# A change to a kernel

A Trainium2 kernel in raw Bass. Each change is traced through the code before it is run; then its result is given, and at the end why.

## The inputs

From the reference program:

~~~python
kernel_name = 'mk_vit_tower_d1_tok_img768_9ef5e4'
~~~

The reference program's inputs, by name, type and shape:

~~~text
x: float32 [4, 3, 224, 224]
L0_tok_p1_kqv_w: float32 [192, 27]
L0_tok_p1_kqv_b: float32 [192]
L0_tok_p1_proj_w: float32 [64, 64]
L0_tok_p1_proj_b: float32 [64]
L0_tok_p1_n1_g: float32 [27]
L0_tok_p1_n1_b: float32 [27]
L0_tok_p1_n2_g: float32 [64]
L0_tok_p1_n2_b: float32 [64]
L0_tok_p1_m1_w: float32 [64, 64]
L0_tok_p1_m1_b: float32 [64]
L0_tok_p1_m2_w: float32 [64, 64]
L0_tok_p1_m2_b: float32 [64]
L0_tok_p1_w: float32 [32, 64]
L0_tok_p2_kqv_w: float32 [192, 576]
L0_tok_p2_kqv_b: float32 [192]
L0_tok_p2_proj_w: float32 [64, 64]
L0_tok_p2_proj_b: float32 [64]
L0_tok_p2_n1_g: float32 [576]
L0_tok_p2_n1_b: float32 [576]
L0_tok_p2_n2_g: float32 [64]
L0_tok_p2_n2_b: float32 [64]
L0_tok_p2_m1_w: float32 [64, 64]
L0_tok_p2_m1_b: float32 [64]
L0_tok_p2_m2_w: float32 [64, 64]
L0_tok_p2_m2_b: float32 [64]
L0_tok_p2_w: float32 [32, 64]
L0_tok_proj_w: float32 [768, 576]
L0_tok_proj_b: float32 [768]
L0_attn_A: float32 [768, 16]
L0_attn_W_B: float32 [768, 16]
L0_attn_b_B: float32 [16]
L0_attn_W_C: float32 [768, 16]
L0_attn_b_C: float32 [16]
L0_attn_W_D: float32 [768, 1]
L0_attn_b_D: float32 [1]
L0_attn_p_Delta: float32 [768]
L0_ffn_enc_w: float32 [768, 64]
L0_ffn_enc_b: float32 [64]
L0_ffn_sw_w: float32 [64, 8]
L0_ffn_sw_b: float32 [8]
L0_ffn_w1: float32 [8, 768, 64]
L0_ffn_b1: float32 [8, 64]
L0_ffn_w2: float32 [8, 64, 768]
L0_ffn_b2: float32 [8, 768]
~~~

## The kernel

This version passes the check below. Parts that the changes do not touch are left out, as marked.

~~~python
from contextlib import ExitStack
import numpy as np
import concourse.bass as bass
from concourse import mybir
F32 = mybir.dt.float32
BF16 = mybir.dt.bfloat16
ALU = mybir.AluOpType
ACT = mybir.ActivationFunctionType
B = 4
IMG = 224
G = 4
F1 = 27
# ... lines 13 to 16 left out
T = 448
CH = 112
NCH = T // CH
U = 4
R1 = T // IMG
GROWS = IMG // G
# ... lines 23 to 39 left out
def performer1(nc, sem, x, w, c, t1):
    with ExitStack() as ctx:
        def sb(name, shape):
            return ctx.enter_context(nc.sbuf_tensor(name, shape, F32))
        ps = ctx.enter_context(nc.psum_tensor("ps1", [128, 8, 512], F32))
        def bank(k, n=T, rows=128):
            return ps[0:rows, k, 0:n]
        def pair(u):
# ... lines 48 to 52 left out
        def pair_banks(u):
            return ps[:, pair(u):pair(u) + 2, 0:T]
        half = (slice(0, 64), slice(64, 128))
        def at(n):
            return (0, 2, 5)[n % 3] if n < LEAD else 0
        def token_rows(n):
            return ps[0:CH, at(n):at(n) + 2, :].rearrange("p k (c n) -> p k c n", c=2)
        ident = sb("ident", [128, 128])
# ... lines 61 to 103 left out
        kp = sb("kp", [CH, 2, NCH, 128])
        ht = sb("ht", [CH, 2, NCH, 128])
# ... lines 106 to 113 left out
        loads = [(ident, c["ident"]), (bd32, c["bd32"]), (srep, c["srep"]), (cen1, c["cen1"]),
# ... lines 115 to 163 left out
        s_st = [sem("p1_out_stored_even"), sem("p1_out_stored_odd")]
# ... lines 165 to 170 left out
        def _(sp):
# ... lines 172 to 174 left out
            for quad in range(NU1 // U):
                b, j = divmod(quad, J1)
                after(sp, s_cen, U * (quad - 1))
                for g in range(G):
                    for ch in range(3):
                        row = GROWS * g + j * (R1 * U)
                        src = bass.AP(x.tensor, (b * 3 + ch) * (XROWS * XP) + row * XP,
                                      [[XP, 3], [1, 3], [1, R1 * U * XP]])
                        sp.dma_start(xt[32 * g + 9 * ch:32 * g + 9 * ch + 9, quad % 2, :],
                                     src).then_inc(s_x[quad % 2], 16)
        @block.gpsimd
        def _(pool):
# ... lines 187 to 190 left out
            for u in range(NU1):
                b, s = divmod(u, BU1)
                pool.wait_ge(s_ob, u + 1)
                for p in range(2):
                    for gl_ in range(2):
                        row = 1 + GROWS * (2 * p + gl_) + R1 * s
                        dst = bass.AP(t1.tensor, b * (E * T1ROWS * IMG) + row * IMG, [[T1ROWS * IMG, E], [1, T]])
                        pool.dma_start(dst, ob[64 * gl_:64 * gl_ + 64, u % 2, p, :]).then_inc(s_st[u % 2], 16)
            pool.wait_ge(s_zst, 16)
            for par in range(2):
                pool.wait_ge(s_st[par], 64 * (NU1 // 2))
        @block.tensor
        def _(pe):
# ... lines 204 to 220 left out
            def quadrants(u, weights, data):
                for p in range(2):
                    for r in range(2):
                        last = mm(ps[half[r ^ p], pair(u) + p, 0:T], weights[half[r], half[r]],
                                  data[half[r], p, :], start=True, stop=True)
                return last
            def centre(n):
# ... lines 228 to 232 left out
                mm(bank(at(n)), cen1[:, :], rows[:, :, 0:IMG], start=True, stop=True).then_inc(s_cen, 1)
            def variance(n):
                pe.wait_ge(s_sq, n + 1)
                mm(bank(at(n) + 1), mean27[:, :], sq[:, n % 2, :], start=True, stop=True).then_inc(s_var, 1)
            def k_form(n):
                pe.wait_ge(s_h, n + 1)
                mm(bank(at(n)), gkq[:, 0, :], h[:, n % HR, :], start=True, stop=True).then_inc(s_gk, 1)
            def tokens(n):
                pe.wait_ge(s_hu, n + 1)
                for ch in range(NCH):
                    cs = slice(ch * CH, ch * CH + CH)
                    o = ps[0:CH, at(n) + ch // 2, 256 * (ch % 2):256 * (ch % 2) + 256]
# ... lines 245 to 247 left out
            def keys(n):
# ... lines 249 to 251 left out
                for ch in range(NCH):
                    last = mm(bank(7, 128), kp[:, n % 2, ch, :], ht[:, n % 2, ch, :],
                              start=(n % BU1 == 0 and ch == 0), stop=(n % BU1 == BU1 - 1 and ch == NCH - 1))
# ... lines 255 to 276 left out
            def y_product(u):
# ... lines 278 to 282 left out
                for p in range(2):
                    mm(bank(pair(u) + p), myb[half[p], b % 2, p], qpn[half[p], u % 3, :], start=True, stop=False)
                for p in range(2):
                    last = mm(bank(pair(u) + p), wvyb[half[p], p], h[half[p], u % HR, :], start=False, stop=True)
# ... lines 287 to 368 left out
        def _(act):
# ... lines 370 to 373 left out
            def key_features(n):
                act.wait_ge(s_tok, n + 1)
                fn(kp[:, n % 2].rearrange("p (k c) n -> p k c n", k=2), token_rows(n)[:, :, :, 0:128],
# ... lines 377 to 383 left out
            def y_deviation(u):
                act.wait_ge(s_var2, u + 1)
                fn(rs2[:, u % 2, 0, :], bank(pair(u)), ACT.Ln, bias=eps64[:, :]).then_inc(s_ln2, 1)
                for r in range(2):
                    fn(rs2[half[1 - r], u % 2, 1, :], ps[half[r], pair(u) + 1, 0:T], ACT.Ln,
# ... lines 389 to 394 left out
            for n in range(SLOTS + 1):
# ... lines 396 to 398 left out
                if n < NU1:
                    act.wait_ge(s_cen, n + 1)
                    fn(sq[:, n % 2, :], bank(at(n)), ACT.Square).then_inc(s_sq, 1)
                    act.wait_ge(s_var, n + 1)
                    fn(rs[:, n % 2, :], bank(at(n) + 1), ACT.Ln, bias=eps1[:, :]).then_inc(s_ln, 1)
# ... lines 404 to 430 left out
        def _(dve):
# ... lines 432 to 434 left out
            def spread(a):
                return a.unsqueeze(1).to_broadcast([128, 2, 64])
# ... lines 437 to 460 left out
            cp(wki[:, 128:256], ident[:, :]).then_inc(s_prep, 1)
            for dst, lo in ((wki[:, 0:128].rearrange("p (g m) -> p g m", g=4), 0), (wwq[:, :, :], 32)):
                tt(dst, ps[:, 4, lo:lo + 32].unsqueeze(1).to_broadcast([128, 4, 32]),
# ... lines 464 to 468 left out
            def centred_scaled(n):
                dve.wait_ge(s_rs, n + 1)
                tt(h[:, n % HR, :], bank(at(n)), rs[:, n % 2, :], ALU.mult).then_inc(s_h, 1)
            def k_form(n):
                dve.wait_ge(s_gk, n + 1)
                tt(hu[:, n % 2, :], bank(at(n)), h[:, n % HR, :], ALU.mult).then_inc(s_hu, 1)
# ... lines 475 to 485 left out
            def out_sum(u):
                dve.wait_ge(s_o, u + 1)
                after(dve, s_st[u % 2], 64 * (u // 2))
# ... lines 489 to 548 left out
BP = BU // 2
NP = NU // 2
RV = BP + 6
RQ = RV // 2
# ... lines 553 to 560 left out
def performer2(nc, sem, w, c, t1, t2):
    with ExitStack() as ctx:
        def sb(name, shape):
            return ctx.enter_context(nc.sbuf_tensor(name, shape, F32))
        ps = ctx.enter_context(nc.psum_tensor("ps2", [128, 8, 512], F32))
        def bank(k, n=T, rows=128):
            return ps[0:rows, k, 0:n]
        half = (slice(0, 64), slice(64, 128))
        turned = ps[0:CH, 3:5, :].rearrange("p k (c n) -> p k c n", c=2)
# ... lines 570 to 573 left out
        ident = sb("ident2", [128, 128])
# ... lines 575 to 635 left out
        kp = sb("kp2", [128, T])
        vt = sb("vt2", [CH, NCH, 192])
        vp = sb("v_pairs", [128, RV, T])
# ... lines 639 to 645 left out
        loads = [(ident, c["ident"]), (ones576, c["ones576"]), (sqk, c["sqk"]), (dd64, c["dd64"]),
# ... lines 647 to 654 left out
        s_set = sem("p2_buffers_set")
# ... lines 656 to 663 left out
        s_st = sem("p2_statistics")
# ... lines 665 to 708 left out
        def _(sp):
# ... lines 710 to 733 left out
            sp.wait_ge(s_set, 3)
# ... lines 735 to 739 left out
            for own in half:
                sp.dma_start(wc[own, 1, :], wb[:, 2, :]).then_inc(s_wc, 16)
# ... lines 742 to 749 left out
        def _(pool):
            add = nc.gpsimd.tensor_tensor
            pool.memset(ob[0:64, 0, 0, 0:S2], 0.0).then_inc(s_zero, 1)
            pool.memset(xt[:, :, :, :], 0.0).then_inc(s_set, 1)
            pool.memset(x4[:, :, :, :], 0.0).then_inc(s_set, 1)
# ... lines 755 to 759 left out
            pool.sem_inc(s_set, 1)
# ... lines 761 to 769 left out
            for m in range(NU):
                n = m // 2
                pool.wait_ge(s_x[n % 3], 128 * (n // 3 + 1))
                after(pool, s_st, n - 1)
# ... lines 774 to 777 left out
        def _(pe):
# ... lines 779 to 807 left out
            def statistics(n):
# ... lines 809 to 817 left out
                last.then_inc(s_st, 1)
            def taps(n, o):
                cols = slice(64 * o, 64 * o + 64)
                for j in range(3):
                    for g in range(2):
                        mm(ps[half[g], o, 0:T], wa[:, j, cols],
                           xt[:, 2 * (n % 3) + g, 0:TR2, j:j + 2 * S2 - 1:2], start=(j == 0), stop=False)
                for g in range(2):
                    mm(ps[half[g], o, 0:T], wc[:, 0, cols], x4[:, 2 * (n % 3) + g, :, 0:2 * S2 - 1:2],
# ... lines 827 to 841 left out
                if n % BP == 1:
                    after(pe, s_yw, 3 * (n // BP))
                taps(n, 2)
                for g in range(2):
                    last = last_tap(n, 2, g, g)
                last.then_inc(s_v, 1)
            def logits(n):
                at = (half[1 - n % 2], half[n % 2])
                pe.wait_ge(s_kqn, n + 1)
                after(pe, s_kp, 2 * n)
                after(pe, s_kva, 2 * n)
                for o in range(2):
                    mm(ps[at[o], 5, 0:T], wf2[:, :], kq[:, o, :], start=True, stop=False)
                pe.wait_ge(s_kqs, 2 * (n + 1))
                for o in range(2):
                    last = mm(ps[at[o], 5, 0:T], sqk[:, :], kqs[:, o, :], start=False, stop=True)
                last.then_inc(s_lg, 1)
            def transposes(n):
                own = half[1 - n % 2]
# ... lines 861 to 872 stand in the diff
                for ch in range(NCH):
                    last = mm(ps[:, 5, 448:512], vt[:, ch, 0:128], vt[:, ch, 128:192],
                              start=(ch == 0), stop=(ch == NCH - 1))
                last.then_inc(s_kv, 1)
            def matrix(b):
                pe.wait_ge(s_mw, 2 * (b + 1))
                pe.wait_ge(s_vn, BP * (b + 1))
                mm(bank(2, 129), kvr[:, :, :].rearrange("p a m -> p (a m)"), rr[:, :], start=True, stop=False)
                mm(bank(2, 129), srep[:, :], rows[:, :], start=False, stop=True).then_inc(s_mp, 1)
            def quadrants(q, weights, data, start):
                for p in range(2):
                    for r in range(2):
                        last = mm(ps[half[r ^ p], quad_banks(q) + p, 0:T], weights[half[r], half[r]], data(p, r),
                                  start=start, stop=True)
                return last
            def from_q(q, weights):
                for p in range(2):
                    mm(bank(quad_banks(q) + p), weights[half[p], q // J2 % 2].rearrange("p a m -> p (a m)"),
                       qq[half[p], q % RQ, :], start=True, stop=False)
            def second(stage, q):
                b = q // J2
                at, u = 2 * q % RV, q % 2
# ... lines 895 to 902 left out
                if stage == 1:
                    pe.wait_ge(s_qn, q + 1)
                    from_q(q, ycw)
                    quadrants(q, c64bd, lambda p, r: vp[half[r], at + p, :], False).then_inc(s_yc, 1)
# ... lines 907 to 940 left out
        def _(act):
# ... lines 942 to 948 left out
            def features(n):
                b, i = divmod(n, BP)
                own, other = half[1 - n % 2], half[n % 2]
# ... lines 952 to 957 left out
                fn(kp[own, :], ps[own, 5, 0:T], ACT.Exp, bias=blq[own, n % 2:n % 2 + 1],
                   accum_out=ks[own, b % 2, i // 2:i // 2 + 1]).then_inc(s_kp, 1)
# ... lines 960 to 980 left out
            for n in range(LAST):
                u = n % 2
                if n < NP:
                    act.wait_ge(s_st, n + 1)
# ... lines 985 to 1012 left out
        def _(dve):
# ... lines 1014 to 1021 left out
            tt(wa[:, :, :], wa[:, :, :], ga[:, :].unsqueeze(2).to_broadcast([128, 3, 192]), ALU.mult).then_inc(s_pd, 1)
            tt(wb[:, :, :], wb[:, :, :], gb[:, :].unsqueeze(2).to_broadcast([64, 3, 192]), ALU.mult).then_inc(s_pd, 1)
# ... lines 1024 to 1026 left out
            cp(bvr[:, :], bv[:, :].to_broadcast([64, 128])).then_inc(s_pd, 1)
            dve.wait_ge(s_pd, 4)
            dve.wait_ge(s_pm, 2)
            tt(wa[:, :, :], wa[:, :, :], bank(4, 192).unsqueeze(1).to_broadcast([128, 3, 192]),
               ALU.subtract).then_inc(s_pd, 1)
            tt(wb[:, :, :], wb[:, :, :], bank(4, 192, 64).unsqueeze(1).to_broadcast([64, 3, 192]),
# ... lines 1033 to 1044 left out
            def operands(b):
                dve.wait_ge(s_kva, 2 * BP * (b + 1))
                after(dve, s_mp, b)
                cp(kvr[:, :, :], kvacc[:, b % 2, :].unsqueeze(1).to_broadcast([128, 4, 32])).then_inc(s_mw, 1)
# ... lines 1049 to 1052 left out
            def weights(b):
                dve.wait_ge(s_mp, b + 1)
                ts(kps[:, b % 2:b % 2 + 1], ps[:, 2, 128:129], 1.0 / M, None, ALU.mult).then_inc(s_kps, 1)
                for dst, lo, mask in ((ycw, 64, pm2s), (yw, 0, pm2)):
                    nc.vector.scalar_tensor_tensor(dst[:, b % 2], ps[:, 2, lo:lo + 64].unsqueeze(1)
                                                   .to_broadcast([128, 2, 64]), 1.0 / M, mask[:, :, :], ALU.mult,
# ... lines 1059 to 1061 left out
            def second(stage, q):
# ... lines 1063 to 1080 left out
                if stage == 4:
                    at = 2 * q % RV
                    dve.wait_ge(s_o, q + 1)
                    after(dve, s_t2[u], 64 * (q // 2))
                    nc.vector.scalar_tensor_tensor(ob[:, u], both(q), bo[:, :], vp[:, at:at + 2, :], ALU.add,
                                                   ALU.add).then_inc(s_ob, 1)
            for n in range(LAST):
# ... lines 1088 to 1099 left out
                if n < NP:
# ... lines 1101 to 1104 left out
                    tt(kq[:, :, :], ps[:, 0:2, 0:T], rs[:, u:u + 1, :].to_broadcast([128, 2, T]),
# ... lines 1106 to 1112 left out
                if n < NP:
                    dve.wait_ge(s_v, n + 1)
                    if n >= RV:
                        dve.wait_ge(s_ob, (n - RV) // 2 + 1)
                    tt(vp[:, n % RV, :], bank(2), rs[:, u, :], ALU.mult).then_inc(s_vn, 1)
# ... lines 1118 to 1122 left out
                    after(dve, s_mw, 2 * (b - 1))
                    for g in range(2):
                        kv = ps[half[g], 5, 448 + 32 * g:480 + 32 * g]
                        if r == 0:
                            cp(kvacc[half[g], b % 2, :], kv).then_inc(s_kva, 1)
                        else:
                            dve.wait_ge(s_kva, 2 * (n - 1))
                            tt(kvacc[half[g], b % 2, :], kvacc[half[g], b % 2, :], kv, ALU.add).then_inc(s_kva, 1)
S3 = S2 // 2
L = S3 * S3
TR3 = T // S3
J3 = S3 // TR3
D = 768
DC = D // 128
N = 16
Q = N // 4
NX = 8
NR = 64
MT = NX * NR // 128
# ... lines 1142 to 1147 stand in the diff
CAP = 30.0
def others(n):
    i, k = divmod(n, STEPS)
    return i * (STEPS - len(OWN)) + sum(j not in OWN for j in range(k + 1))
def owned(n):
    return n + 1 - others(n)
def tail(nc, sem, w, c, t2, w1c, xd, dd, bcd, out):
    with ExitStack() as ctx:
        def sb(name, shape, dt=F32):
            return ctx.enter_context(nc.sbuf_tensor(name, shape, dt))
        ps = ctx.enter_context(nc.psum_tensor("ps3", [128, 8, 512], F32))
        def bank(k, n=T, rows=slice(0, 128)):
# ... lines 1160 to 1189 stand in the diff
        wv = sb("w1_or_w2", [128, MT * D])
        b1 = sb("b1", [128, MT])
        dg = sb("dg3", [128, 4 * STEPS, 32])
        x3 = sb("x3", [128, TR3 + 1, S2 + 2])
        h = sb("h3", [128, 3, DC, T])
        sq = sb("sq3", [128, 3, T])
        rs1 = sb("rs1", [128, T])
        rs2 = sb("rs2t", [128, T])
# ... lines 1198 to 1208 stand in the diff
        m1 = sb("mx8", [CH, NCH])
        m2 = sb("my8", [CH, NCH])
        sm = sb("sm8", [CH, NCH])
        gm = sb("gm", [128, MT, T])
        ot = sb("ot", [CH, 2, D])
        ai, sel32, encb, wm = gm[:, 0, 0:4 * STEPS], gm[:, 1, 0:32], gm[:, 2, 0:CH], gm[:, 3, 0:6]
        few, up = slice(64, 64 + FEW), slice(64, 128)
        wpj = wpb[0:64, :].rearrange("p (j d) -> p j d", d=D)
        sel8 = wpb[few, 0:MT * 128].rearrange("p (m d) -> p m d", d=128)
        b2 = wpb[few, MT * 128:MT * 128 + D]
        rest = MT * 128 + D
        oh8 = wpb[few, rest:rest + T]
        xe = wpb[up, rest + T:rest + 2 * T]
        sw = wpb[up, rest + 2 * T:rest + 2 * T + NX]
        w1 = wv[:, :].rearrange("p (c m) -> p c m", c=DC)
        w2 = wv[:, :].rearrange("p (m d) -> p m d", d=D)
        br, cr = slice(0, N), slice(32, 32 + N)
        loads = [(ident[:, :], c["ident"]), (jm[:, :], c["jm768"]), (sel32[:, :], c["sel32"]),
                 (sel8, c["sel8"]), (desc[:, :, :], c["desc"]), (eps[:, :], c["eps64"]), (e8[:, :], c["e8"]),
                 (cap[:, :], c["cap"]), (wpa[:, :, :], w["wpa"]), (wpj, w["wpb"]), (pbias[:, :], w["pbias"]),
                 (wbc[:, :, :], w["wbc"]), (wz[:, :, :], w["wz"]), (bbc[:, :], w["bbc"]), (pd[:, :], w["pd"]),
                 (bd[:, :], w["bd"]), (aa[:, :], w["aa"]), (enc[:, :, :], w["enc"]), (encb[up, :], w["encb"]),
# ... lines 1231 to 1233 left out
        s_set = sem("t_buffers_set")
# ... lines 1235 to 1274 left out
        s_st = sem("t_last_states_kept")
# ... lines 1276 to 1309 left out
        def _(sp):
# ... lines 1311 to 1325 left out
                sp.wait_ge(s_hw, DC * (i + 1))
                store(h[:, i % 3], xd, i, s_xst, s_xr)
            def store_delta(i):
                sp.wait_ge(s_dl, DC * (i + 1))
                store(dl, dd, i, s_dst, s_dr)
            def store_bc(i):
                sp.wait_ge(s_bcs, 2 * (i + 1))
                for q in range(Q):
                    after(sp, s_lb[q], 16 * (i - 1))
                    after(sp, s_lc[q], 16 * (i - 1))
                sp.dma_start(bcd[i % 2, 0], bcs[br, :]).then_inc(s_bst, 16)
                sp.dma_start(bcd[i % 2, 1], bcs[cr, :]).then_inc(s_bst, 16)
            def spread(i, dc):
                if i == UNITS:
                    return
                if dc == 0:
                    sp.wait_ge(s_xst, 64 * (i + 1))
                    sp.wait_ge(s_dst, 64 * (i + 1))
                read = STEPS * i + Q * (dc - 1)
# ... lines 1345 to 1351 stand in the diff
                             bass.AP(dd.tensor, at, src)).then_inc(s_dr[dc % 2], 16)
            def spread_row(dst, i, which, q):
                return sp.dma_start(dst, bass.AP(bcd.tensor, ((i % 2) * 2 + which) * (N * T) + 4 * q * T,
                                                 [[0, 32], [T, 4], [1, T]]))
            def spread_b(i, q):
                if i < UNITS:
                    sp.wait_ge(s_bst, 32 * (i + 1))
                    after(sp, s_v, STEPS * (i - 1) + STEPS - Q + q + 1)
                    spread_row(bt[:, q, :], i, 0, q).then_inc(s_lb[q], 16)
            def spread_c(i, q):
                if i < UNITS:
                    for own in (True, False):
                        k = max((k for k in range(q, STEPS, Q) if (k in OWN) == own), default=None)
                        if i >= 1 and k is not None:
                            n = STEPS * (i - 1) + k
                            sp.wait_ge(s_cv if own else s_cm, 2 * owned(n) if own else others(n))
                    spread_row(ct[:, q, :], i, 1, q).then_inc(s_lc[q], 16)
# ... lines 1369 to 1375 stand in the diff
            sp.wait_ge(s_w1c, 16)
            load_x(1)
            store_h(0)
            store_bc(0)
            for q in range(Q):
                spread_b(0, q)
                spread_c(0, q)
            store_delta(0)
            spread(0, 0)
            for i in range(UNITS):
                for k in range(STEPS):
                    if k % 4 == 0 and k < STEPS - 4:
                        spread(i, k // 4 + 1)
                    if i >= 1 and k == 0:
                        spread_b(i, 3)
                    if i >= 1 and k < 3:
                        spread_c(i, k + 1)
                    if k == 1 and i >= 2:
                        sp.wait_ge(s_o, 2 * NCH * (i - 1))
# ... lines 1395 to 1405 left out
                        store_delta(i + 1)
                    if k == 20:
                        spread(i + 1, 0)
                    if k > 20:
                        spread_b(i + 1, k - 21)
                    if k == 23:
                        spread_c(i + 1, 0)
            sp.wait_ge(s_o, 2 * NCH * (UNITS - 1))
            sp.dma_start(w1, w1c).then_inc(s_wv, 16)
            sp.wait_ge(s_hm, MT * UNITS)
            sp.dma_start(w2, w["w2"]).then_inc(s_wv, 16)
        @block.gpsimd
        def _(pool):
            tt = nc.gpsimd.tensor_tensor
            def weigh_in(i, k):
                dc, q = divmod(k, Q)
                if dc == 0:
                    pool.wait_ge(s_lb[q], 16 * (i + 1))
                if q == 0:
# ... lines 1425 to 1431 stand in the diff
                if dc == 0:
                    pool.wait_ge(s_lc[q], 16 * (i + 1))
                if k in OWN:
# ... lines 1435 to 1447 stand in the diff
               ai[:, :].unsqueeze(2).to_broadcast([128, 4 * STEPS, 32]), ALU.mult).then_inc(s_dgm, 1)
            for i in range(UNITS):
                for k in range(STEPS):
                    weigh_in(i, k)
                    if k >= 2:
                        weigh_out(i, k - 2)
                    elif i >= 1:
                        weigh_out(i - 1, STEPS - 2 + k)
            for k in range(STEPS - 2, STEPS):
                weigh_out(UNITS - 1, k)
        @block.tensor
        def _(pe):
            mm = nc.tensor.matmul
            def squares_sum(i, ln, into, chunks):
                for dc in chunks:
                    pe.wait_ge(s_sq[ln], DC * i + dc + 1)
                    mm(into, jm[:, :], sq[:, dc % 3, :], start=(dc == 0), stop=(dc == DC - 1)).then_inc(s_var[ln], 1)
            def over_chunks(into, weights, i):
                for dc in range(DC):
# ... lines 1467 to 1474 left out
            def front(i, k):
                if P_PJ <= k < P_PJ + DC:
                    dc = k - P_PJ
                    cols = slice(128 * dc, 128 * dc + 128)
# ... lines 1479 to 1483 left out
                    taps(bank(BF), lambda j: wpa[:, j, cols], lambda j: wpj[:, j, cols])
# ... lines 1485 to 1487 left out
                if k == P_VAR[0]:
                    pe.wait_ge(s_mu, i + 1)
                    squares_sum(i, 0, bank(BF), range(0, 3))
                if k == P_VAR[1]:
                    squares_sum(i, 0, bank(BF), range(3, DC))
                if k == P_Z:
                    pe.wait_ge(s_ln[0], i + 1)
                    over_chunks(bank(BF), lambda dc: wz[:, dc, :], i).then_inc(s_z, 1)
                if k == P_BC:
                    after(pe, s_he, MT * (i - 1))
                    over_chunks(ps[0:48, BS, 0:T], lambda dc: wbc[:, dc, :], i).then_inc(s_bc, 1)
            def step(i, k):
                dc, q = divmod(k, Q)
                n = STEPS * i + k
                if q == 0:
                    after(pe, s_hy, DC * i + dc)
                if k in OWN:
                    pe.wait_ge(s_cv, 2 * owned(n))
# ... lines 1506 to 1512 stand in the diff
                    mm(bank(YB), ident[:, :], h[:, i % 3, dc, :], start=False, stop=True).then_inc(s_hs, 1)
            def mlp(i, k):
                if k == P_SQ[0]:
                    after(pe, s_oa, 2 * NCH * i)
                    pe.wait_ge(s_bcs, 2 * min(i + 2, UNITS))
                    squares_sum(i, 1, bank(BS), range(0, 3))
                if k == P_MEAN:
                    pe.wait_ge(s_hy, DC * (i + 1))
                    over_chunks(bank(BX), lambda dc: jm[:, :], i).then_inc(s_mean, 1)
                if k == P_SQ[1]:
                    squares_sum(i, 1, bank(BS), range(3, DC))
                if k == P_ENC:
                    pe.wait_ge(s_ms, i + 1)
                    over_chunks(ps[up, BX, 0:T], lambda dc: enc[:, dc, :], i).then_inc(s_en, 1)
                if P_IN <= k < P_IN + MT:
                    m = k - P_IN
                    if m == 0:
                        pe.wait_ge(s_wv, 16 * (2 * i + 1))
# ... lines 1531 to 1534 left out
                if k == P_LOG:
                    pe.wait_ge(s_xe, i + 1)
                    for ch in range(NCH):
                        at = NX * ch
                        last = mm(ps[0:CH, BX, at:at + NX], xe[:, ch * CH:ch * CH + CH], sw, start=True, stop=True)
                    last.then_inc(s_lgp, 1)
                if k == P_TURN:
                    pe.wait_ge(s_r, ROUTE * (i + 1))
                    for ch in range(NCH):
                        last = mm(ps[few, BX, ch * CH:ch * CH + CH], eq[:, ch, :], ident[0:CH, 0:CH],
# ... lines 1545 to 1557 left out
                for o in range(2 * NCH):
                    if P_OUT[o] != k:
                        continue
                    ch, half = divmod(o, 2)
                    cs, lo = slice(ch * CH, ch * CH + CH), half * (D // 2)
# ... lines 1563 to 1565 left out
                    if o >= 2:
                        pe.wait_ge(s_oa, 2 * NCH * i + o - 1)
                    into = ps[0:CH, pair_bank(o), :]
# ... lines 1569 to 1571 left out
                    for j in range(DC // 2):
                        last = mm(into[:, 128 * j:128 * j + 128], h[:, i % 3, half * (DC // 2) + j, cs],
                                  ident[:, :], start=False, stop=(j == DC // 2 - 1))
# ... lines 1575 to 1578 left out
            mm(ps[0:CH, YB, 0:NX], encb[up, :], sw, start=True, stop=True).then_inc(s_pm, 1)
# ... lines 1580 to 1601 left out
        def _(act):
# ... lines 1603 to 1612 left out
            def front(i, k):
                dc = k - A_HW
                if 0 <= dc < DC:
                    act.wait_ge(s_pj, (DC + 1) * i + dc + 1)
                    if dc == 0:
                        after(act, s_o, 2 * NCH * (i - 2))
                    fn(h[:, i % 3, dc, :], bank(BF), ACT.Identity, bias=pbias[:, dc:dc + 1]).then_inc(s_hw, 1)
                if k == A_MU:
                    act.wait_ge(s_pj, (DC + 1) * (i + 1))
                    fn(means(i), ps[few, BF, 0:T], ACT.Identity, bias=mub[few, :]).then_inc(s_mu, 1)
# ... lines 1623 to 1627 left out
                if k == A_RS:
                    act.wait_ge(s_var[0], DC * (i + 1))
                    after(act, s_bcs, 2 * i)
                    fn(rs1[:, :], bank(BF), ACT.Ln, bias=eps[:, :]).then_inc(s_ln[0], 1)
                    act.wait_ge(s_ln[0], i + 1)
                    fn(rs1[:, :], rs1[:, :], ACT.Exp, scale=-0.5).then_inc(s_rs[0], 1)
                for half in range(2):
                    if k == A_MX[half]:
                        act.wait_ge(s_zs, i + 1)
                        after(act, s_dst, 64 * i)
                        for dc in range(3 * half, 3 * half + 3):
                            fn(dl[:, dc, :], bank(BF), ACT.Relu, scale=-1.0, bias=pc[:, dc:dc + 1]).then_inc(s_mx, 1)
                for half in range(2):
                    if k == A_SP[half]:
                        part = dl[:, 3 * half:3 * half + 3, :]
                        act.wait_ge(s_mx, DC * i + 3 * half + 3)
                        fn(part, part, ACT.Exp, scale=-1.0, bias=cap[:, :]).then_inc(s_ea, 1)
                        act.wait_ge(s_ea, 2 * i + half + 1)
                        fn(part, part, ACT.Ln, bias=1.0).then_inc(s_l1, 1)
            def keep_states(i, k):
                n = STEPS * i + k
# ... lines 1649 to 1655 stand in the diff
                    return
# ... lines 1657 to 1663 stand in the diff
                if k in OWN:
                    act.wait_ge(s_cv, 2 * owned(n) + pair - 1)
                    at = 4 * k + 2 * pair
                    fn(st[:, at:at + 2], decays(pair)[:, :, T - 1], ACT.Copy).then_inc(s_sv, 1)
                    act.wait_ge(s_sv, 2 * owned(n) + pair - 1)
                else:
                    act.wait_ge(s_sc, 2 * others(n) + pair - 1)
            def add_to_h(i, dc):
                act.wait_ge(s_hs, DC * i + dc + 1)
                if dc == 0:
                    act.wait_ge(s_xst, 64 * (i + 1))
                fn(h[:, i % 3, dc, :], bank(YB), ACT.Copy).then_inc(s_hy, 1)
            def step(i, k):
                dc, q = divmod(k, Q)
                n = STEPS * i + k
                if q == 0:
                    act.wait_ge(s_dr[dc % 2], 16 * ((DC // 2) * i + dc // 2 + 1))
                for g in range(4):
                    if g % 2 == 0 and n > 0:
                        free_pair(n - 1, g // 2)
                    fn(decay(g), dr[:, dc % 2, g, :], ACT.Exp,
                       scale=aa[:, 4 * k + g:4 * k + g + 1]).then_inc(s_a, 1)
            def mlp(i, k):
# ... lines 1687 to 1695 left out
                if k == A_RS2:
                    act.wait_ge(s_vr, i + 1)
                    fn(rs2[:, :], bank(BS), ACT.Ln, bias=eps[:, :]).then_inc(s_ln[1], 1)
                    act.wait_ge(s_ln[1], i + 1)
                    fn(rs2[:, :], rs2[:, :], ACT.Exp, scale=-0.5).then_inc(s_rs[1], 1)
                if k == A_EX:
                    act.wait_ge(s_r, ROUTE * i + 3)
                    fn(ex[:, :, :], ps[0:CH, BX, 0:NCH * NX].rearrange("p (h e) -> p h e", e=NX),
                       ACT.Exp).then_inc(s_rx, 1)
                if k == A_GL:
                    for m in range(MT):
                        act.wait_ge(s_he, MT * i + m + 1)
                        fn(gm[:, m, :], gm[:, m, :], ACT.Gelu, bias=b1[:, m:m + 1]).then_inc(s_gl, 1)
                    act.preload_act_table_set(BOTH)
                for o in range(2 * NCH):
                    if A_OUT[o] != k:
                        continue
                    ch, half = divmod(o, 2)
                    act.wait_ge(s_o, 2 * NCH * i + o + 1)
                    if half == 0:
                        after(act, s_out[ch % 2], 16 * (2 * i + ch // 2))
                    fn(ot[:, ch % 2, half * (D // 2):(half + 1) * (D // 2)], ps[0:CH, pair_bank(o), 0:D // 2],
                       ACT.Copy).then_inc(s_oa, 1)
                    if half == 1:
                        act.wait_ge(s_oa, 2 * NCH * i + o + 1)
                        dst = bass.AP(out.tensor, b * (L * D) + s * (T * D) + ch * CH * D, [[D, CH], [1, D]])
                        act.dma_start(dst, ot[:, ch % 2, :]).then_inc(s_out[ch % 2], 16)
# ... lines 1723 to 1729 stand in the diff
            for i in range(UNITS + 1):
                for k in range(TAIL if i == UNITS else STEPS):
                    if i >= 1 and k == 3:
                        add_to_h(i - 1, DC - 1)
                    if i < UNITS and k >= 7 and k % 4 == 3:
                        add_to_h(i, k // 4 - 1)
                    if i < UNITS:
                        start_states(i, k)
                        step(i, k)
                    if i >= 1 and k == 0:
                        keep_states(i - 1, STEPS - 1)
                    elif i < UNITS and k > 0:
                        keep_states(i, k - 1)
                    if i >= 2 and k + STEPS < TAIL:
                        mlp(i - 2, k + STEPS)
                    if i >= 1:
                        mlp(i - 1, k)
                    if i + 1 < UNITS:
                        front(i + 1, k)
# ... lines 1749 to 1751 left out
        def _(dve):
# ... lines 1753 to 1756 left out
            def over(a2):
                return a2.unsqueeze(2).to_broadcast([CH, NCH, NX])
            def front(i, k):
# ... lines 1760 to 1762 left out
                    tt(bank(BF), bank(BF), rs1[:, :], ALU.mult).then_inc(s_zs, 1)
                if k == V_BC:
                    dve.wait_ge(s_rs[0], i + 1)
                    dve.wait_ge(s_bc, i + 1)
                    after(dve, s_bst, 32 * i)
                    rows = ps[0:48, BS, 0:T]
                    tt(rows, rows, rs1[0:48, :], ALU.mult).then_inc(s_bn, 1)
                    dve.wait_ge(s_bn, i + 1)
                    stt(bcs[br, :], ps[br, BS, 0:T], bbc[br, :], rs1[br, :], ALU.add, ALU.mult).then_inc(s_bcs, 1)
                    ts(bcs[cr, :], ps[cr, BS, 0:T], bbc[cr, :], None, ALU.add).then_inc(s_bcs, 1)
                for half in range(2):
                    if k == V_DL[half]:
                        dve.wait_ge(s_mx, DC * (i + 1))
                        dve.wait_ge(s_l1, 2 * i + half + 1)
                        for dc in range(3 * half, 3 * half + 3):
                            stt(dl[:, dc, :], bank(BF), pd[:, dc:dc + 1], dl[:, dc, :], ALU.add,
                                ALU.max).then_inc(s_dl, 1)
            def weigh(i, k, g):
                n = STEPS * i + k
# ... lines 1782 to 1796 stand in the diff
                first = i % J3 == 0
                if not first:
# ... lines 1799 to 1811 stand in the diff
                    weigh(i, k, 2 * pair)
                    weigh(i, k, 2 * pair + 1)
                    if k in OWN:
                        own_scan(i, k, pair)
                    else:
                        scan(i, k, pair)
            def mlp(i, k):
                if k == V_VAR:
                    dve.wait_ge(s_ms, i + 1)
                    dve.wait_ge(s_var[1], DC * (i + 1))
                    tt(bank(BS), bank(BS), rs2[:, :], ALU.subtract).then_inc(s_vr, 1)
                if k == V_ENC:
                    dve.wait_ge(s_rs[1], i + 1)
                    dve.wait_ge(s_en, i + 1)
                    after(dve, s_lgp, i)
                    tt(xe, ps[up, BX, 0:T], rs2[up, :], ALU.mult).then_inc(s_xe, 1)
                if V_IN <= k < V_IN + MT:
                    m = k - V_IN
                    dve.wait_ge(s_hm, MT * i + m + 1)
                    if m == 0:
                        after(dve, s_o, 2 * NCH * i)
                    tt(gm[:, m, :], bank(BS), rs2[:, :], ALU.mult).then_inc(s_he, 1)
                lg = ps[0:CH, BX, 0:NCH * NX].rearrange("p (h e) -> p h e", e=NX)
                hit = ps[0:CH, BX, NCH * NX:2 * NCH * NX].rearrange("p (h e) -> p h e", e=NX)
# ... lines 1836 to 1853 left out
                    after(dve, s_tr, i)
                    tt(eq[:, :, 0:NX], hit, over(sm[:, :]), ALU.mult).then_inc(s_r, 1)
                if k == V_OH:
                    dve.wait_ge(s_tr, i + 1)
                    dve.wait_ge(s_mu, i + 1)
                    after(dve, s_o, 2 * NCH * i)
                    tt(oh8, ps[few, BX, 0:T], means(i), ALU.add).then_inc(s_oh, 1)
                for m in range(MT):
                    if V_MASK[m] != k:
                        continue
                    dve.wait_ge(s_gl, MT * i + m + 1)
                    dve.wait_ge(s_mk, MT * i + m + 1)
                    tt(gm[:, m, :], gm[:, m, :], bank(pair_bank(m)), ALU.mult).then_inc(s_gm, 1)
            dve.sem_inc(s_in, 1)
            dve.wait_ge(s_w, 16 * len(loads))
            nc.vector.reciprocal(ai[:, :], aa[:, :]).then_inc(s_pd, 1)
            ts(pd[:, :], pd[:, :], bd[:, :], None, ALU.add).then_inc(s_pd, 1)
            dve.wait_ge(s_pd, 2)
            ts(pc[:, :], pd[:, :], -1.0, CAP, ALU.mult, ALU.add).then_inc(s_pd, 1)
# ... lines 1873 to 1879 stand in the diff
            dve.wait_ge(s_pd, 7)
            tt(wpa[:, :, :], wpa[:, :, :], wma[:, :, NX:NX + 1].to_broadcast([128, 3, D]), ALU.subtract).then_inc(s_pd, 1)
            tt(wpj, wpj, wmb[:, :, NX:NX + 1].to_broadcast([64, 3, D]), ALU.subtract).then_inc(s_pd, 1)
            dve.wait_ge(s_pm, 1)
            nc.vector.reduce_sum(pm[:, :], bank(BF, DC), mybir.AxisListType.X).then_inc(s_pd, 1)
            dve.wait_ge(s_pd, 10)
            ts(pbias[:, :], pbias[:, :], pm[:, :], None, ALU.subtract).then_inc(s_pd, 1)
            tt(mub[:, :], pm[:, :], e8[:, :], ALU.mult).then_inc(s_pd, 1)
            dve.wait_ge(s_pm, 2)
            for ch in range(NCH):
                last = tt(swb[:, ch, :], swb[:, ch, :], ps[0:CH, YB, 0:NX], ALU.add)
            last.then_inc(s_pd, 1)
            dve.wait_ge(s_pm, 3)
            tt(enc[:, :, :], enc[:, :, :], bank(BX, NR).unsqueeze(1).to_broadcast([128, DC, NR]),
               ALU.subtract).then_inc(s_pd, 1)
            dve.wait_ge(s_pm, 4)
            for half in range(2):
                own = slice(3 * half, 3 * half + 3)
                tt(w1[:, own, :], w1[:, own, :], bank(BS, NX * NR).unsqueeze(1).to_broadcast([128, 3, NX * NR]),
# ... lines 1899 to 1929 left out
def shape_constants():
    f = np.float32
    c = {}
    c["ident"] = np.eye(128, dtype=f)
# ... lines 1934 to 1943 left out
    pm = np.zeros((128, 2, 2, 64), f)
    for g in range(G):
        pm[32 * g:32 * g + 32, g // 2, g % 2] = 1
    c["pmask"] = pm
# ... lines 1948 to 1964 left out
    c["e8"] = (np.arange(128) == 64 + NX).astype(f)[:, None]
    c["cap"] = np.full((128, 1), CAP, f)
    c["desc"] = np.tile(np.arange(NX, 0, -1, dtype=f), (CH, NCH, 1))
# ... lines 1968 to 1972 left out
def layouts(a):
# ... lines 1974 to 1991 left out
    for name in ("m1", "m2"):
        bd = np.zeros((128, 128), f)
        bd[:64, :64] = bd[64:, 64:] = t[f"p1_{name}_w"].T
        w[f"{name}bd1"] = bd
# ... lines 1996 to 2005 left out
    for name in ("m1", "m2"):
        bd = np.zeros((128, 128), f)
        bd[:64, :64] = bd[64:, 64:] = t[f"p2_{name}_w"].T
        w[f"{name}bd2"] = bd
# ... lines 2010 to 2018 left out
    w["bbc"] = np.concatenate([s["b_B"], np.zeros(32 - N, f), s["b_C"], np.zeros(80, f)])[:, None]
    w["pd"] = chunks(s["p_Delta"])
    w["bd"] = np.tile(s["b_D"], 128)[:, None]
    w["aa"] = s["A"].reshape(DC, 4, 32, Q, 4).transpose(2, 4, 0, 3, 1).reshape(128, 4 * STEPS)
    r = {k[len("L0_ffn_"):]: v for k, v in a.items() if k.startswith("L0_ffn_")}
    w["enc"], w["encb"] = chunks(r["enc_w"]), np.repeat(r["enc_b"][:, None], CH, 1)
    w["sw"], w["swb"] = r["sw_w"], np.tile(r["sw_b"], (CH, NCH, 1))
# ... lines 2026 to 2045 left out
~~~

## The check

Each version is built for the chip and then run in the instruction-level simulator with its race detector on. The run must end, and the outputs must be finite and agree with the reference within bounds. A version can fail by a data race, a semaphore race, a deadlock, NaN or inf, wrong values, a read of memory that it has not written, or a refusal by the build. The simulator fills memory that was never written with NaN and refuses most reads of bytes that still belong to an earlier tile. The race detector takes semaphore waits and drains, with what follows from them, as order. Queue order serves between TensorE's matmuls and transposes, except in the row-tile case below; on another engine it does not order a compute instruction's write after an earlier compute instruction's read, whatever the distance. It also counts as data races, when nothing orders them, two engines on one PSUM bank and 32-partition quadrant, reads included; two matmuls from different row tiles of one tiling mode into one bank and quadrant; and two Pool instructions in which different Q7 cores both read or both write the same 16 partitions, the cores being counted from each operand's start partition. A wait on an engine's compute instruction covers its earlier compute instructions. Most reads of SBUF or PSUM bytes last written under another tensor's name are refused, padding included.

## Change 1, to the kernel above

~~~diff
--- before.py
+++ after.py
@@ -861,12 +861,15 @@
                 pe.wait_ge(s_vn, n + 1)
                 if n + 1 < NP:
                     pe.wait_ge(s_va, n + 2)
+                for ch in range(NCH):
+                    cols = slice(ch * CH, ch * CH + CH)
+                    at = 256 * (ch % 2)
+                    mm(ps[0:CH, 3 + ch // 2, at:at + 128], vp[:, n % RV, cols], ident[:, :], start=True, stop=True)
                 pe.wait_ge(s_kp, 2 * (n + 1))
                 for ch in range(NCH):
                     cols = slice(ch * CH, ch * CH + CH)
-                    o = ps[0:CH, 3 + ch // 2, 256 * (ch % 2):256 * (ch % 2) + 192]
-                    mm(o[:, 0:128], vp[:, n % RV, cols], ident[:, :], start=True, stop=True)
-                    last = mm(o[:, 128:192], kp[own, cols], ident[own, own], start=True, stop=True)
+                    at = 256 * (ch % 2) + 128
+                    last = mm(ps[0:CH, 3 + ch // 2, at:at + 64], kp[own, cols], ident[own, own], start=True, stop=True)
                 last.then_inc(s_tr, 1)
             def keys_values(n):
                 pe.wait_ge(s_vt, n + 1)
@@ -1142,6 +1145,7 @@
 STEPS = Q * DC
 UNITS = B * J3
 RING = 6
+GW = T + 4
 AR, YB, BS, BX, BF = 4, 4, 5, 6, 7
 OWN = ()
 FEW = NX + 1
@@ -1160,30 +1164,31 @@
             return ps[rows, k, 0:n]
         flat = ps[:, :, :].rearrange("p k n -> p (k n)")
         def decay(g):
-            at = g // 2 * 1024 + g % 2 * (T + 1)
-            return flat[:, at + 1:at + T + 1]
+            at = g // 2 * 1024 + g % 2 * GW
+            return flat[:, at + 2:at + T + 2]
         def decays(pair):
-            row = flat[:, 1024 * pair:1024 * pair + 2 * T + 2]
-            return row.rearrange("p (g t) -> p g t", g=2)[:, :, 1:T + 1]
+            row = flat[:, 1024 * pair:1024 * pair + 2 * GW]
+            return row.rearrange("p (g t) -> p g t", g=2)[:, :, 2:T + 2]
         ident = sb("ident3", [128, 128])
         jm = sb("jm768", [128, 128])
         desc = sb("desc", [CH, NCH, NX])
-        eps = sb("eps3", [128, 1])
-        e8 = sb("e8", [128, 1])
-        cap = sb("cap", [128, 1])
+        small = sb("small3", [128, 8])
+        eps = small[:, 0:1]
+        e8 = small[:, 1:2]
+        cap = small[:, 2:3]
         wpa = sb("wpa", [128, 3, D])
         wpb = sb("wpb", [128, 3 * D])
         wma = sb("wma", [128, 3, FEW])
         wmb = sb("wmb", [64, 3, FEW])
         pbias = sb("pbias", [128, DC])
-        pm = sb("pm", [128, 1])
-        mub = sb("mub", [128, 1])
+        pm = small[:, 3:4]
+        mub = small[:, 4:5]
         wbc = sb("wbc", [128, DC, 48])
         wz = sb("wz", [128, DC, 128])
-        bbc = sb("bbc", [128, 1])
+        bbc = small[:, 5:6]
         pd = sb("pd", [128, DC])
         pc = sb("pc", [128, DC])
-        bd = sb("bd", [128, 1])
+        bd = small[:, 6:7]
         aa = sb("aa", [128, 4 * STEPS])
         enc = sb("enc", [128, DC, NR])
         swb = sb("swb", [CH, NCH, NX])
@@ -1198,11 +1203,11 @@
         bcs = sb("bcs", [128, T])
         dl = sb("dl", [128, DC, T])
         mu = sb("mu", [128, 2, T])
-        xr = sb("xr", [128, 2, 4 * T + 1])
+        xr = sb("xr", [128, 8 * T + 2])[:, 2:].rearrange("p (a t) -> p a t", a=2)
         dr = sb("dr", [128, 2, 4, T])
         bt = sb("bt", [128, Q, T])
         ct = sb("ct", [128, Q, T])
-        v = sb("v3", [128, RING, 4, T + 1])
+        v = sb("v3", [128, RING, 4, GW])
         st = sb("st3", [128, 4 * STEPS])
         ex = sb("ex", [CH, NCH, NX])
         eq = sb("eq", [CH, NCH, FEW])
@@ -1345,7 +1350,7 @@
                 at = ((i % 2) * DC + dc) * (128 * T)
                 src = [[4 * T, 32], [0, 4], [1, 4 * T]]
                 after(sp, s_v, read)
-                sp.dma_start(xr[:, dc % 2, 1:],
+                sp.dma_start(xr[:, dc % 2, :],
                              bass.AP(xd.tensor, at, src)).then_inc(s_xr[dc % 2], 16)
                 after(sp, s_a, 4 * read)
                 sp.dma_start(dr[:, dc % 2, :, :].rearrange("p i t -> p (i t)"),
@@ -1369,7 +1374,7 @@
             for dst, src in loads:
                 sp.dma_start(dst, src).then_inc(s_w, 16)
             sp.dma_start(w1, w["w1"]).then_inc(s_wv, 16)
-            sp.wait_ge(s_set, 6)
+            sp.wait_ge(s_set, 7)
             load_x(0)
             sp.wait_ge(s_pd, 16)
             sp.dma_start(w1c, w1).then_inc(s_w1c, 16)
@@ -1425,7 +1430,7 @@
                     pool.wait_ge(s_xr[dc % 2], 16 * ((DC // 2) * i + dc // 2 + 1))
                 n = STEPS * i + k
                 after(pool, s_ns, n + 1 - RING)
-                tt(v[:, n % RING, :, 1:T + 1], xr[:, dc % 2, 1:].rearrange("p (i t) -> p i t", i=4), bt[:, q:q + 1, :].to_broadcast([128, 4, T]),
+                tt(v[:, n % RING, :, 2:T + 2], xr[:, dc % 2, :].rearrange("p (i t) -> p i t", i=4), bt[:, q:q + 1, :].to_broadcast([128, 4, T]),
                    ALU.mult).then_inc(s_v, 1)
             def weigh_out(i, k):
                 dc, q = divmod(k, Q)
@@ -1435,13 +1440,14 @@
                     return
                 n = STEPS * i + k
                 pool.wait_ge(s_st, others(n))
-                tt(v[:, n % RING, :, 1:T + 1], v[:, n % RING, :, 1:T + 1], ct[:, q:q + 1, :].to_broadcast([128, 4, T]),
+                tt(v[:, n % RING, :, 2:T + 2], v[:, n % RING, :, 2:T + 2], ct[:, q:q + 1, :].to_broadcast([128, 4, T]),
                    ALU.mult).then_inc(s_cm, 1)
             pool.memset(x3[:, :, :], 0.0).then_inc(s_set, 1)
             pool.memset(st[:, :], 0.0).then_inc(s_set, 1)
             pool.memset(eq[:, :, :], 0.0).then_inc(s_set, 1)
             pool.memset(wma[:, :, :], 0.0).then_inc(s_set, 1)
             pool.memset(wmb[:, :, :], 0.0).then_inc(s_set, 1)
+            pool.memset(v[:, :, :, T + 2:GW], 0.0).then_inc(s_set, 1)
             pool.wait_ge(s_w, 16 * len(loads))
             pool.wait_ge(s_pd, 1)
             tt(dg[:, :, :], sel32[:, :].unsqueeze(1).to_broadcast([128, 4 * STEPS, 32]),
@@ -1506,7 +1512,7 @@
                 else:
                     pe.wait_ge(s_cm, others(n))
                 for g in range(4):
-                    last = mm(ps[32 * g:32 * g + 32, YB, 0:T], dg[:, 4 * k + g, :], v[:, n % RING, g, 1:T + 1],
+                    last = mm(ps[32 * g:32 * g + 32, YB, 0:T], dg[:, 4 * k + g, :], v[:, n % RING, g, 2:T + 2],
                               start=(q == 0), stop=False)
                 last.then_inc(s_ns, 1)
                 if q == Q - 1:
@@ -1649,7 +1655,7 @@
                 if k in OWN:
                     return
                 act.wait_ge(s_sc, 2 * others(n))
-                fn(st[:, 4 * k:4 * k + 4], v[:, n % RING, :, T], ACT.Copy).then_inc(s_st, 1)
+                fn(st[:, 4 * k:4 * k + 4], v[:, n % RING, :, T + 1], ACT.Copy).then_inc(s_st, 1)
             def start_states(i, k):
                 n = STEPS * i + k
                 if k in OWN:
@@ -1657,7 +1663,7 @@
                 after(act, s_ns, n + 1 - RING)
                 if i >= 1:
                     act.wait_ge(s_st, others(n - STEPS))
-                fn(v[:, n % RING, :, 0], st[:, 4 * k:4 * k + 4], ACT.Copy,
+                fn(v[:, n % RING, :, 1], st[:, 4 * k:4 * k + 4], ACT.Copy,
                    scale=0.0 if i % J3 == 0 else 1.0).then_inc(s_s0, 1)
             def free_pair(n, pair):
                 i, k = divmod(n, STEPS)
@@ -1723,7 +1729,7 @@
             act.sem_inc(s_in, 1)
             act.wait_ge(s_w, 16 * len(loads))
             act.wait_ge(s_pd, 16)
-            act.wait_ge(s_set, 6)
+            act.wait_ge(s_set, 7)
             act.preload_act_table_set(BOTH)
             for k in range(STEPS):
                 front(0, k)
@@ -1782,15 +1788,15 @@
                 if g == 0:
                     dve.wait_ge(s_v, n + 1)
                 dve.wait_ge(s_a, 4 * n + g // 2 * 2 + 2)
-                row = v[:, n % RING, g, 1:T + 1]
+                row = v[:, n % RING, g, 2:T + 2]
                 stt(row, decay(g), aa[:, 4 * k + g:4 * k + g + 1], row, ALU.subtract, ALU.mult).then_inc(s_wt, 1)
             def scan(i, k, pair):
                 n = STEPS * i + k
-                row = v[:, n % RING, 2 * pair:2 * pair + 2, :].rearrange("p g t -> p (g t)")
+                row = v[:, n % RING, 2 * pair:2 * pair + 2, :].rearrange("p g t -> p (g t)")[:, 1:GW + T + 2]
                 if pair == 0:
                     dve.wait_ge(s_s0, others(n))
                 dve.wait_ge(s_wt, 4 * n + 2 * pair + 2)
-                nc.vector.tensor_tensor_scan(row, flat[:, 1024 * pair:1024 * pair + 2 * T + 2], row, 0.0, ALU.mult,
+                nc.vector.tensor_tensor_scan(row, flat[:, 1024 * pair + 1:1024 * pair + GW + T + 2], row, 0.0, ALU.mult,
                                              ALU.add).then_inc(s_sc, 1)
             def own_scan(i, k, pair):
                 n = STEPS * i + k
@@ -1799,13 +1805,13 @@
                     dve.wait_ge(s_sv, 2 * owned(n - STEPS) + pair - 1)
                 for g in range(2 * pair, 2 * pair + 2):
                     dve.wait_ge(s_wt, 4 * n + g + 1)
-                    nc.vector.tensor_tensor_scan(decay(g), decay(g), v[:, n % RING, g, 1:T + 1],
+                    nc.vector.tensor_tensor_scan(decay(g), decay(g), v[:, n % RING, g, 2:T + 2],
                                                  0.0 if first else st[:, 4 * k + g:4 * k + g + 1], ALU.mult,
                                                  ALU.add).then_inc(s_sp, 1)
                 if k // Q == 0 and pair == 0:
                     dve.wait_ge(s_lc[k % Q], 16 * (i + 1))
                 dve.wait_ge(s_sp, 4 * owned(n) + 2 * pair - 2)
-                tt(v[:, n % RING, 2 * pair:2 * pair + 2, 1:T + 1], decays(pair),
+                tt(v[:, n % RING, 2 * pair:2 * pair + 2, 2:T + 2], decays(pair),
                    ct[:, k % Q:k % Q + 1, :].to_broadcast([128, 2, T]), ALU.mult).then_inc(s_cv, 1)
             def step(i, k):
                 for pair in range(2):
@@ -1873,7 +1879,7 @@
             nc.vector.reduce_sum(wm[:, 0:3], wpa[:, :, :], mybir.AxisListType.X).then_inc(s_pd, 1)
             nc.vector.reduce_sum(wm[0:64, 3:6], wpj, mybir.AxisListType.X).then_inc(s_pd, 1)
             nc.vector.memset(ps[:, 0:AR, :], 0.0).then_inc(s_set, 1)
-            dve.wait_ge(s_set, 6)
+            dve.wait_ge(s_set, 7)
             dve.wait_ge(s_pd, 5)
             ts(wma[:, :, NX], wm[:, 0:3], 1.0 / D, None, ALU.mult).then_inc(s_pd, 1)
             ts(wmb[:, :, NX], wm[0:64, 3:6], 1.0 / D, None, ALU.mult).then_inc(s_pd, 1)
~~~

### Trace

1. The diff, hunk by hunk.
- performer2 `transposes`: the four `vp` products into banks 3 and 4 move above the `s_kp` wait; the `kp` products stay below it.
- Constants: `GW = T + 4`, that is 452 for T = 448.
- `decay` and `decays`: row pitch in PSUM banks 0 to 3 goes from T + 1 to GW, data from offset 1 to offset 2.
- `eps`, `e8`, `cap`, `pm`, `mub`, `bbc`, `bd` become columns 0 to 6 of `small3` [128, 8].
- `xr` becomes a view past two leading columns; `v` becomes [128, RING, 4, GW].
- `spread`, `weigh_in`, `weigh_out`: slices follow the new offsets.
- A new Pool memset of `v[:, :, :, T + 2:GW]` increments `s_set`; three waits go from 6 to 7.
- TensorE `step`: data slice 2:T + 2.
- ACT: the last state is read at T + 1, the start state written at column 1.
- DVE `weigh`, `scan`, `own_scan`: new offsets; the scan spans 1 to GW + T + 2 of a flattened pair.

2. performer2. Before, iteration n waited for `s_vn`, `s_va` and `s_kp`, then wrote banks 3 and 4. Now `vp` products start after `s_vn >= n + 1` and `s_va >= n + 2` only. Does `vp[:, n % RV]` exist then? `tt(vp[:, n % RV, :], bank(2), rs[:, u, :], ALU.mult).then_inc(s_vn, 1)` answers yes. Were banks 3 and 4 already read by the `turned` copies of n - 1? `keys_values` opens with `pe.wait_ge(s_vt, n + 1)`, and if `keys_values(n - 1)` stands ahead of `transposes(n)` on TensorE, the copy is done. The loop that calls them is left out, as is the engine of the copies, so this place stays open and bears no verdict. Inside one iteration, columns 0:128 and 128:192 of each 256 do not overlap, and each product is a lone start/stop group, so clearing the bits of the bank loses no partial sum.

3. Small columns. `eps[:, :]`, `e8[:, :]`, `cap[:, :]`, `bbc[:, :]` and `bd[:, :]` are filled by `loads`, each a [128, 1] view. `pm` is written by `reduce_sum(pm[:, :], ...)` and `mub` by the following `tt`. Column 7 is written by nobody, but is it read? No printed use takes it. The bytes of the columns are disjoint, so no new overlap appears. Slicing such as `mub[few, :]` and `bbc[br, :]` on a view keeps the partition from dim 0. These close.

4. `xr`. The allocation is 8T + 2 = 3586 columns; `[:, 2:]` leaves 3584, which splits as 2 x 1792. `sp.dma_start(xr[:, dc % 2, :], ...)` writes 1792 = 4T elements and `weigh_in` reads the same 4T as four rows of 448. The two skipped columns have no reader.

5. PSUM rows. Pair 0: g = 0 data at 2..449, g = 1 data at 454..901; pair 1 the same from 1024. 2 * GW = 904, below 1024, so pair 0 stays in banks 0 and 1. The gaps 0, 1, 450 to 453, 902 and 903 are zeroed by `nc.vector.memset(ps[:, 0:AR, :], 0.0)`, AR being 4 banks. The ACT Exp writes only the data columns, so the gaps stay zero. `decays` returns [:, :, 2:T + 2], matching `decay`. With `OWN = ()`, `own_scan` never runs.

6. `s_set`. Increments: Pool x3, st, eq, wma, wmb and the new one, six; the DVE memset, one. Total 7, and the three waits ask for 7. No wait is starved.

7. The scan's SBUF operand. `row` is the pair flattened to 904 elements, cut to `[:, 1:GW + T + 2]`, that is 1..901, and the PSUM operand is flat 1..901 of the pair: both 901 long. Which columns does it touch?
- 1: start state of g = 0.
- 2..449: data of g = 0.
- 450, 451: columns T + 2 and T + 3 of g = 0.
- 452: column 0 of g = 1.
- 453: column 1 of g = 1, its start state.
- 454..901: data of g = 1.

Who writes each? Start states: `fn(v[:, n % RING, :, 1], ...)`. Data: `weigh_in` over 2:T + 2 and then `weigh`. Columns 450 and 451: the new memset `v[:, :, :, T + 2:GW]`, whose upper end GW = 452 is exclusive.

8. Column 0 of g = 1, element 452. Is there any writer before the first scan? `weigh_in`, `weigh`, `weigh_out`: 2:T + 2. `start_states`: column 1. Memset: 450 and 451 of each g. No printed line writes column 0. Under the old layout column 0 was the start state, and the hunk at `start_states` moved exactly that write to column 1. The left-out lines are unchanged, and the old code needed no other writer of column 0.

9. First trip: i = 0, k = 0, n = 0, slot 0, pair 0. DVE waits `s_s0` >= others(0) = 1 and `s_wt` >= 2, both met. The scan reads elements 1..901 of slot 0, among them 452. Those bytes are either fresh, holding NaN, or last written under a tensor of performer1 or performer2, whose stacks have been freed. Either way the read is of memory not written as `v3`. Pair 1 meets the same at column 0 of g = 3, and slots 1 to 5 at n = 1..5.

10. Does the zero decay rescue it? At 452 the result is 0 * state + v[452], so v[452] itself. At 453 it is 0 * that + start state; with NaN it stays NaN and floods 454..901. Finite stale bytes would be killed by the zero at 453, so the values would be right on a chip, but the check refuses the read. In later rounds (n = 6, slot 0) the scan's own output has written element 452; only the first six reads per pair are at fault.

11. Remaining places. The last state at column T + 1 = 449 is the last data element. TensorE reads 2:T + 2, after `pe.wait_ge(s_cm, others(n))`. `start_states` on column 1 keeps its `s_ns` wait. The memset is a four-level pattern of 2-element runs in SBUF on Pool, ordered to the scan by `s_set`.

12. Weighing. The certain fault is the scan's read of column 0 in odd rows, met on the first scan on every schedule. Ordering of banks 3 and 4 in performer2 is merely open. The forecast is a refusal of a read of unwritten memory, with NaN as the second name for the same fault should those bytes be fresh and the read go unrefused.

Verdict before the run: it reads memory that it has not written, or goes out of bounds (chance of passing: 4 in 100).

### Result

The version read memory that it had not written, or went out of bounds.

~~~text
RuntimeError: Attempt to read data for sbuf tensor v3 (id: 163) accessed memory that's potentially conflicting with
  - q_quads (line 564, 
~~~

## Trying a fix

Steps 8 and 9 found it. The message names `v3` as read and `q_quads` as the conflicting tensor; the list is cut at "line 564, ". Column 0, flattened element 452, needs one write, ordered before the scan. Printed lines show no other such slip.

~~~diff
--- before.py
+++ after.py
@@ -1448,4 +1448,5 @@
             pool.memset(wma[:, :, :], 0.0).then_inc(s_set, 1)
             pool.memset(wmb[:, :, :], 0.0).then_inc(s_set, 1)
+            pool.memset(v[:, :, :, 0:1], 0.0)
             pool.memset(v[:, :, :, T + 2:GW], 0.0).then_inc(s_set, 1)
             pool.wait_ge(s_w, 16 * len(loads))
~~~

Every element from 1 to 901 of a pair now has a writer under `v3` before its first scan. The new memset carries no increment, so `s_set` still totals 7; the wait on the next Pool memset covers it, being earlier on that engine. No space is added. Risk remains in the moved `vp` products of performer2, whose callers are left out, and in any fault that the refused read hid. A pass is likely. Chance of passing: 82 in 100.

The patched version passed the check.

The run confirms that zeroing column 0 clears the refused read and that the wait on the next Pool memset covers the uncounted one, at least in the simulator; the patched version was not run on a chip. The patch cures the fault: the scan now reads zeros there. It adds no wait, gives up no part of the change, and leaves the reordering in performer2 in place.

## Why change 1 failed

The rule comes from the check: most reads of SBUF or PSUM bytes last written under another tensor's name are refused, padding included. That element 452 is the byte concerned is read from the code. In the passing kernel the pitch was T + 1 and column 0 held the start state, so every scanned byte was written before the scan.

On a chip (not run) the scan gives 0 * state + stale value at 452 and 0 * stale value + start at 453, the PSUM gap being zero. Finite stale bytes are harmless there; NaN or infinity would spoil 453 to 901. Which they are, the code does not settle.

The trace in hindsight. Steps 7 to 9 decided it. Step 10 rightly limits the harm to non-finite bytes. Step 8 says "No printed line writes column 0"; the scan's own output writes column 0 of the odd rows, as step 10 states, though none does before the first scan. Step 9 left the choice between fresh NaN and an earlier tensor; the message settles it for the reported bytes. Step 2 rested on the left-out call loop and copies for banks 3 and 4; the patched version keeps that reordering and met no fault in the simulator. The new `small3`, `xr` and PSUM pitch pass too.

To carry over. When a change moves columns or adds padding and an instruction, such as a scan over flattened rows, reads across it, list every element that the instruction reads, padding included, and name its writer under the same tensor before the first read of each buffer slot.
